# A change to a kernel

A Trainium2 kernel in raw Bass. Each change is traced through the code before it is run; then its result is given, and at the end why.

## The inputs

The reference program's inputs, by name, type and shape:

~~~text
L0_attn_a_x: float32 [8, 1024, 256]
L0_attn_a_delta_W: float32 [256, 256]
L0_attn_a_delta_b: float32 [256]
L0_attn_a_B_W: float32 [16, 256]
L0_attn_a_B_b: float32 [16]
L0_attn_a_C_W: float32 [16, 256]
L0_attn_a_C_b: float32 [16]
L0_attn_a_A_log: float32 [256, 16]
L0_attn_a_dt_bias: float32 [256]
L0_attn_a_tau: float32 [16]
L0_attn_a_Wi_W: float32 [16, 256]
L0_attn_a_Wi_b: float32 [16]
L0_attn_a_Wr_W: float32 [16, 16]
L0_attn_a_sel_W: float32 [256, 16]
L0_attn_a_sel_b: float32 [256]
L0_attn_a_h0: float32 [1, 16]
L0_attn_b_Wq: float32 [256, 256]
L0_attn_b_Wk: float32 [256, 256]
L0_attn_b_Wv: float32 [256, 256]
L0_attn_b_Wf: float32 [16, 256]
L0_attn_b_Wg1: float32 [16, 256]
L0_attn_b_Wg2: float32 [256, 16]
L0_attn_b_ln_w: float32 [256]
L0_attn_b_Wo: float32 [256, 256]
L0_ffn_Wr: float32 [256, 8]
L0_ffn_W1: float32 [8, 256, 1024]
L0_ffn_W2: float32 [8, 1024, 256]
~~~

## The kernel

This version passes the check below. Parts that the changes do not touch are left out, as marked.

~~~python
from contextlib import ExitStack
import numpy as np
import concourse.bass as bass
from concourse import mybir
ALU = mybir.AluOpType
ACT = mybir.ActivationFunctionType
AX = mybir.AxisListType
F32 = mybir.dt.float32
BF16 = mybir.dt.bfloat16
U32 = mybir.dt.uint32
P = 128
B, S, D = 8, 1024, 256
T = B * S
NT = T // P
TB = S // P
DC = D // P
NS = 16
E, FF = 8, 1024
FC = FF // P
CAP = int(1.25 * T / E)
FILL = 3
SLOTS = E * CAP + P
H, HD = 16, 16
HALF = 512
DT = 0.1
EPS = 1e-5
NEG = -1e30
def until(eng, sem, value):
    eng.wait_ge(sem, value + 1)
def until_moved(eng, sem, value):
    eng.wait_ge(sem, value)
class Tally:
    def __init__(self, sem, base=0):
        self.sem, self.base, self.n = sem, base, 0
    def inc(self, ins, k=1):
        ins.then_inc(self.sem, k)
        self.n += k
        return ins
    def here(self):
        return self.base + self.n
def link(eng, tally, ins):
    tally.inc(ins)
    until(eng, tally.sem, tally.here())
class Waits:
# ... lines 45 to 49 left out
    def link(self, tally, ins):
        tally.inc(ins)
        self.ge(tally.sem, tally.here())
class Mem:
# ... lines 54 to 56 left out
    def sb(self, name, shape, dt=F32):
        return self.stack.enter_context(self.nc.sbuf_tensor(self.tag + name, shape, dt))
    def ps(self, name, shape=(P, HALF), dt=F32):
        return self.stack.enter_context(self.nc.psum_tensor(self.tag + name, list(shape), dt))
    def sem(self, name, moved=False):
        self.sems.append(self.nc.alloc_semaphore(self.tag + name))
        if not moved:
            self.ordinary.append(self.sems[-1])
        return self.sems[-1]
    def start(self):
        for s in self.ordinary:
            self.nc.sync.sem_inc(s, 1)
        self.nc.all_engine_barrier()
    def clear(self):
        if self.sems:
            self.nc.clear_and_free_semaphores(self.sems)
            self.nc.all_engine_barrier()
def start_loads(nc, g, dram, s_x, s_ident):
# ... lines 75 to 77 left out
    nc.sync.dma_start(g.ident[:, :], dram["ident"]).then_inc(s_ident, 16)
def start_fill(nc, dram, zero, s_z, s_fill):
    rows = SLOTS // P
# ... lines 81 to 83 left out
    for k in range(rows // FILL):
        nc.sync.dma_start(view[:, k * FILL * D:(k + 1) * FILL * D], zero[:, :]).then_inc(s_fill, 16)
def norm_stats(nc, g, tag, s_x=None, s_ident=None):
    with ExitStack() as stack:
# ... lines 88 to 90 left out
        s_dv, s_ve, s_y0 = m.sem("s_dv"), m.sem("s_ve"), m.sem("s_y0")
        m.start()
        with nc.Block() as block:
            @block.vector
            def _(v):
                c = Tally(s_dv)
                for b in range(B):
                    if s_x:
                        until(v, s_x[b], 16)
                    with v.Fori(TB // 4 * b, TB // 4 * (b + 1)) as i:
                        for j in range(4):
                            v.bn_stats(st[:, bass.ds(4 * i + j, 1), :], g.xres[:, bass.ds(4 * i + j, 1), :]).then_inc(s_dv, 1)
# ... lines 103 to 122 left out
            def _(a):
                a.preload_act_table_set("natural_log_exp_and_others")
                until(a, s_ve, 1)
                a.activation(ln[:, :], ve[:, :], ACT.Ln).then_inc(s_dv, 1)
                until(a, s_dv, NT + 7)
                a.activation(y0[:, :], ln[:, :], ACT.Exp, scale=-0.5).then_inc(s_y0, 1)
def norm_tile(v, g, out, i):
    return v.tensor_scalar(out, g.xres[:, bass.ds(i, 1), :], g.mean[:, bass.ds(i, 1)], g.rstd[:, bass.ds(i, 1)],
                           ALU.subtract, ALU.mult)
def ssm_layer(nc, g, dram):
    with ExitStack() as stack:
# ... lines 134 to 156 left out
        ones = m.sb("ones", [P, 1])
        tsum = m.sb("tsum", [P, 1])
        flag = m.sb("flag", [1, 1], U32)
        xn = [m.sb(f"xn{j}", [P, D]) for j in range(2)]
# ... lines 161 to 180 left out
        ring = [m.ps(f"ring{j}") for j in range(2)]
# ... lines 182 to 184 left out
        s_dv, s_xn, s_tp, s_use, s_free = m.sem("s_dv"), m.sem("s_xn"), m.sem("s_tp"), m.sem("s_use"), m.sem("s_free")
# ... lines 186 to 234 left out
        with nc.Block() as block:
# ... lines 236 to 240 left out
            def _(pe):
# ... lines 242 to 244 left out
                nc.tensor.matmul(misc[1][0:1, 0:1], tsum[:, :], ones[:, :], start=True, stop=True).then_inc(s_pre, 1)
                until(pe, s_flag, 1)
                def prepare(b, par):
# ... lines 248 to 251 left out
                    def turn(jp):
                        bank = use(T0 + jp, max(jp - 1, 0))
                        for jj in range(2):
# ... lines 255 to 258 left out
                            last.then_inc(s_tp, 1)
# ... lines 260 to 327 left out
            def _(a):
                a.preload_act_table_set("natural_log_exp_and_others")
                until(a, s_w, 16 * len(loads))
                a.activation(absA[:, :, :], alog[:, :, :], ACT.Exp).then_inc(s_prep, 1)
                def prepare(b, par):
# ... lines 333 to 342 left out
                    def signal():
                        until(a, s_use, b * 8 + 1)
                        a.activation(nh[0][:, :], misc[UZ % 2][0:NS, 0:1], ACT.Exp, scale=2.0 / S, bias=bias2[:, :]).then_inc(s_z, 1)
# ... lines 346 to 354 left out
                    def steps(q):
                        c, h = q // 2, q % 2
                        ps = misc[(UD + q) % 2]
# ... lines 358 to 363 left out
                        a.activation(ab[:, q % 2, :], ps[:, :], ACT.Abs, bias=db[:, c:c + 1]).then_inc(s_free, 1)
# ... lines 365 to 368 left out
                    def b_and_c(h):
# ... lines 370 to 372 left out
                        a.activation(parts[:, h * HALF:(h + 1) * HALF], misc[(UB + h) % 2][0:96, :], ACT.Identity, bias=bcb[:, :]).then_inc(s_bcv, 1)
# ... lines 374 to 384 left out
                def states(b, par, after):
                    until(a, s_dl, b * 4 + 4)
                    for n in range(NS):
                        for q in range(4):
# ... lines 389 to 392 left out
                            a.activation(bcs[:, n % 2, w, h * HALF:(h + 1) * HALF], ring[q % 2][:, :], ACT.Copy).then_inc(s_ev, 1)
                        for c in range(DC):
                            until(a, s_h, b * 2 * NS + max(2 * (n - 1) + c + 1, 0))
                            a.activation(Ad[:, c, :], delta2[par][:, c, :], ACT.Exp, scale=negA[:, c, n:n + 1]).then_inc(s_ad, 1)
                        after(n)
                def output(b):
                    def copy_y():
                        until(a, s_y, (b + 1) * 2 * NS)
                        for c in range(DC):
                            for h in range(2):
                                a.activation(ysb[:, c, h * HALF:(h + 1) * HALF], yps[:, c, h, :], ACT.Copy).then_inc(s_yev, 1)
# ... lines 404 to 408 left out
            def _(v):
# ... lines 410 to 423 left out
                v.tensor_reduce(tsum[:, :], tiny[:, :, :], AX.XY, ALU.add).then_inc(s_prep, 1)
# ... lines 425 to 434 left out
                pre = c.n
                def prepare(b, par):
                    xs, delta, parts = xs2[par], delta2[par], parts2[par]
                    PER = 24
                    c = Tally(s_dv, pre + b * PER)
                    def norm(jp):
                        for j in (2 * jp, 2 * jp + 1):
                            if j >= 2:
                                until(v, s_tp, b * TB + j - 1)
                            norm_tile(v, g, xn[j % 2][:, :], b * TB + j).then_inc(s_xn, 1)
                    def mean():
                        until(v, s_free, prep_base(b) + 4)
                        v.tensor_reduce(gcs[:, :], gp[:, :, :], AX.X, ALU.add).then_inc(s_gc, 1)
# ... lines 448 to 461 left out
                    def softplus(q):
# ... lines 463 to 468 left out
                        dl = delta[:, q // 2, (q % 2) * HALF:(q % 2 + 1) * HALF]
                        v.tensor_tensor(dl, dl, d_, ALU.add).then_inc(s_dl, 1)
                        if q == 3:
                            assert c.n <= PER
                            v.sem_inc(s_dv, PER - c.n)
                    def split():
                        for h in range(2):
                            until(v, s_bcv, b * 2 + h + 1)
                            v.tensor_tensor(br[:, h, :], bcv[:, h, :], parts[:, h * HALF:(h + 1) * HALF], ALU.subtract).then_inc(s_rest, 1)
                    def split_last():
                        for h in range(2):
                            until(v, s_low, b * 2 + h + 1)
                            pt = parts[64:96, h * HALF:(h + 1) * HALF]
                            v.tensor_tensor(pt, br[64:96, h, :], pt, ALU.subtract).then_inc(s_pt, 1)
                    todo = [lambda jp=jp: norm(jp) for jp in range(4)] + [mean, signal, select]
                    todo += [lambda k=k: softplus(k) for k in range(4)] + [split, split_last]
                    return dict(enumerate(todo))
                def states(b, par, after):
                    xs, delta = xs2[par], delta2[par]
# ... lines 488 to 515 left out
                            until(v, s_h, k + ch + 1)
                            until(v, s_y, b * 2 * NS + max(2 * (n - 1) + ch + 1, 0))
                            v.scalar_tensor_tensor(hc[:, ch, :], hh[:, ch, :], invA[:, ch, n:n + 1], Cn, ALU.mult, ALU.mult).then_inc(s_hc, 1)
                        after(n)
                def output(b):
                    def add(jp):
                        until(v, s_yt, b * 4 + jp + 1)
                        xr = g.xres[:, bass.ds(b * TB + 2 * jp, 2), :]
                        v.tensor_tensor(xr, xr, misc[jp % 2][:, :].rearrange("p (j d) -> p j d", j=2), ALU.add).then_inc(s_free, 1)
                    return {jp: lambda jp=jp: add(jp) for jp in range(4)}
                run(v, prepare, states, output,
# ... lines 527 to 559 stand in the diff
            def _(sp):
                for out, src in loads:
                    sp.dma_start(out, src).then_inc(s_w, 16)
# ... lines 563 to 658 stand in the diff
    NK = PAIR * NB
    BT = BLK // P
    ET = CAP // P
    with ExitStack() as stack:
        m = Mem(nc, stack, tag)
        rows = [m.sb(f"rows{q}", [P, ET, D]) for q in range(PAIR)]
        out = [m.sb(f"out{q}", [P, ET, D]) for q in range(PAIR)]
        xT = [m.sb(f"xT{q}", [P, DC, BLK]) for q in range(2)]
        h = [m.sb(f"h{q}", [P, FC, BLK]) for q in range(2)]
        psX = [m.ps(f"psX{q}") for q in range(2)]
        psH = [m.ps(f"psH{q}") for q in range(4)]
        psO = [m.ps(f"psO{q}") for q in range(2)]
# ... lines 671 to 674 left out
        with nc.Block() as block:
            @block.sync
            def _(sp):
                view = lambda t, e: dram[t][bass.ds(e * CAP, CAP), :].rearrange("(p j) d -> p j d", j=ET)
# ... lines 679 to 685 left out
                with sp.Fori(0, E // PAIR - 1) as it:
# ... lines 687 to 691 left out
                for q in range(PAIR):
                    store(E - PAIR + q, q)
                for q in range(PAIR):
                    until(sp, s_out[q], 16 * E // PAIR)
            @block.tensor
            def _(pe):
                with pe.Fori(0, E // PAIR) as it:
                    def turn(k):
# ... lines 700 to 702 left out
                        for j in range(BT):
                            for c in range(DC):
                                last = nc.tensor.transpose(psX[k % 2][:, c * BLK + j * P:c * BLK + (j + 1) * P],
                                                           rows[q][:, (k % NB) * BT + j, c * P:(c + 1) * P], g.ident[:, :])
                        last.then_inc(s_t, 1)
                    def up(k):
# ... lines 709 to 711 left out
                        for f in range(FC):
# ... lines 713 to 715 left out
                            for c in range(DC):
                                last = nc.tensor.matmul(bank[:, half * BLK:(half + 1) * BLK], w1[q][:, c, f * P:(f + 1) * P],
                                                        xT[k % 2][:, c, :], start=(c == 0), stop=(c == DC - 1))
# ... lines 719 to 748 left out
            def _(v):
                with v.Fori(0, E // PAIR) as it:
                    def copy_turned(k):
                        until(v, s_t, it * NK + k + 1)
                        until(v, s_m1, it * NK * 4 + max(4 * (k - 1), 0))
                        v.tensor_copy(xT[k % 2][:, :, :], psX[k % 2][:, :].rearrange("p (c t) -> p c t", c=DC)).then_inc(s_x, 1)
# ... lines 755 to 766 left out
def combine(nc, g, dram, tag, out):
    U = 8
    NI = NT // (2 * U)
    with ExitStack() as stack:
        m = Mem(nc, stack, tag)
        at = [m.sb(f"at{j}", [P, 1], U32) for j in range(2 * U)]
        got = [m.sb(f"got{j}", [P, D]) for j in range(2 * U)]
        t = [m.sb(f"t{j}", [P, D]) for j in range(2 * U)]
        s_at, s_use, s_t, s_a, s_tick = (m.sem(n) for n in ("s_at", "s_use", "s_t", "s_a", "s_tick"))
# ... lines 776 to 778 left out
        with nc.Block() as block:
# ... lines 780 to 788 left out
            def _(p_):
                w = Waits(p_, s_tick)
                with p_.Fori(0, NI) as it:
                    for j in range(2 * U):
# ... lines 793 to 795 left out
                        p_.indirect_dma_start(got[j][:, :], None, dram["eout"],
                                              bass.IndirectOffsetOnAxis(ap=at[j][:, :], axis=0)).then_inc(s_get[j], 16)
            @block.vector
            def _(v):
                def slots(it, group):
                    for j in range(group * U, group * U + U):
                        v.tensor_copy(at[j][:, :], g.gidx[:, bass.ds(it * 2 * U + j, 1)]).then_inc(s_at, 1)
                def add(it, group):
# ... lines 804 to 807 left out
                    for j in js:
                        norm_tile(v, g, t[j][:, :], i[j]).then_inc(s_t, 1)
                    for j in js:
                        until(v, s_t, i[j] + 1)
                        v.scalar_tensor_tensor(t[j][:, :], t[j][:, :], g.nk[:, bass.ds(i[j], 1)], x[j], ALU.mult, ALU.add).then_inc(s_a, 1)
                    for j in js:
                        until(v, s_a, i[j] + 1)
                        until_moved(v, s_get[j], it * 16 + 16)
                        v.scalar_tensor_tensor(x[j], got[j][:, :], g.fe[:, bass.ds(i[j], 1)], t[j][:, :], ALU.mult, ALU.add).then_inc(s_use, 1)
# ... lines 817 to 824 left out
def load_expert(sp, dram, w1, w2, sem, e):
    sp.dma_start(w1[:, :, :], dram["W1"][bass.ds(e * D, D), :].rearrange("(c p) f -> p c f", p=P)).then_inc(sem, 16)
    sp.dma_start(w2[:, :, :], dram["W2"][bass.ds(e * FF, FF), :].rearrange("(c p) f -> p c f", p=P)).then_inc(sem, 16)
def moe_layer(nc, g, dram, tag, s_fill=None, out=None):
# ... lines 829 to 842 left out
        self.sem, self.per = sem, per
# ... lines 844 to 868 left out
def gla_layer(nc, g, dram):
    C, G, HP = TB, 4, 32
    HG = H // G
    with ExitStack() as stack:
# ... lines 873 to 882 left out
        later = m.sb("later", [P, HALF], BF16)
# ... lines 884 to 887 left out
        xn = [xn2[j // 2][:, j % 2, :] for j in range(4)]
# ... lines 889 to 955 left out
        s_w, s_pre, s_dv, s_split, s_tick, s_pre8, s_ln = (m.sem(n) for n in ("s_w", "s_pre", "s_dv", "s_split", "s_tick", "s_chunk", "s_ln"))
# ... lines 957 to 962 left out
        flat = lambda t: t[:, :, :].rearrange("p a b -> p (a b)")
        m.start()
        with nc.Block() as block:
# ... lines 966 to 970 left out
            def _(pe):
                until(pe, s_w, 16 * len(loads))
                until(pe, s_pre, 1)
                with pe.Fori(0, B) as b:
                    fill = lambda name: banks.fill(pe, b, name)
                    for jp in range(4):
                        bank = fill(f"x{jp}")
                        for jj in range(2):
                            e_xn.wait(pe, b, 2 * jp + jj)
# ... lines 980 to 1090 left out
                    for jp in range(4):
                        bank = fill(f"n{jp}")
                        for jj in range(2):
                            e_on.wait(pe, b, 2 * jp + jj)
# ... lines 1095 to 1107 left out
            def _(a):
                with a.Fori(0, B) as b:
                    read = lambda name: banks.read(a, b, name)
                    for jp in range(4):
# ... lines 1112 to 1114 left out
                        a.activation(xnT[:, :, jp * 256:(jp + 1) * 256], bank[:, :].rearrange("p (c t) -> p c t", c=DC),
                                     ACT.Copy).then_inc(e_xT.sem, 1)
# ... lines 1117 to 1120 left out
                    a.activation(zc[:, :], bank[:, 0:C * H], ACT.Copy).then_inc(e_zc.sem, 1)
# ... lines 1122 to 1124 left out
                    for h in range(2):
                        bank = read(f"g{h}")
                        a.activation(g1T[:, h * HALF:(h + 1) * HALF], bank[0:HD, :], ACT.Copy).then_inc(e_g1.sem, 1)
# ... lines 1128 to 1130 left out
                    a.activation(ze[:, :], za[:, :], ACT.Exp, scale=-1.0).then_inc(e_ze.sem, 1)
# ... lines 1132 to 1145 left out
                    a.activation(nl[:, :], n2[:, :], ACT.Ln, scale=float(2 ** 20)).then_inc(e_nl.sem, 1)
                    e_nl.wait(a, b, 0)
                    a.activation(ny[:, :], nl[:, :], ACT.Exp, scale=-0.5).then_inc(e_ny.sem, 1)
                    bank = read("Fn")
                    e_kt.wait_all_before(a, b)
                    a.activation(Ft[:, :], bank[:, C * H:2 * C * H], ACT.Copy).then_inc(e_Ft.sem, 1)
                    a.activation(eF[:, :], bank[:, 0:C * H], ACT.Exp).then_inc(e_Ft.sem, 1)
                    a.activation(dec[:, :], bank[:, C * H:2 * C * H], ACT.Exp).then_inc(e_Ft.sem, 1)
                    for h in range(2):
# ... lines 1155 to 1157 left out
                        a.activation(ftv[:, :], bank[0:96, :], ACT.Copy).then_inc(e_ftv.sem, 1)
                        e_ftv.wait(a, b, h)
                        banks.released(a, f"FT{h}")
                        if h == 0:
                            e_dF.wait(a, b, 0)
                            a.activation(wk[:, :], dF[:, :], ACT.Exp).then_inc(e_wk.sem, 1)
                    def negate(h):
                        e_FP.wait(a, b, h)
                        a.activation(FN[:, h * HALF:(h + 1) * HALF], FP[:, h * HALF:(h + 1) * HALF], ACT.Copy, scale=-1.0).then_inc(e_FN.sem, 1)
                    def copies(c):
                        for name, out, e in (("qT", qT, e_qT), ("kT", kT, e_kT)):
# ... lines 1169 to 1171 left out
                            a.activation(out[c % 3][:, :, :], bank[:, :].rearrange("p (g t) -> p g t", g=G), ACT.Copy).then_inc(e.sem, 1)
                            e.wait(a, b, c)
                            banks.released(a, f"{name}{c}")
                    def copy_intra(c):
# ... lines 1176 to 1178 left out
                        a.activation(oT[:, :], bank[:, :], ACT.Copy).then_inc(e_oT.sem, 1)
# ... lines 1180 to 1183 left out
                    for c in range(C):
                        if c + 1 < C:
                            copies(c + 1)
                        for q in range(G):
# ... lines 1188 to 1193 left out
                            a.activation(Dg[q % 2][:, :, :], bank[:, :].rearrange("p (h t) -> p h t", h=HG), ACT.Exp).then_inc(e_D.sem, 1)
# ... lines 1195 to 1204 left out
                    a.activation(by[:, :], bl[:, :], ACT.Exp, scale=-0.5).then_inc(e_by.sem, 1)
                    for jp in range(4):
# ... lines 1207 to 1209 left out
                        a.activation(onT[jp % 2][:, :], bank[:, :], ACT.Copy).then_inc(e_onT.sem, 1)
# ... lines 1211 to 1213 left out
            def _(p_):
                w = Waits(p_, s_tick)
                with p_.Fori(0, B) as b:
                    w.ge(e_wk.sem, b + 1)
                    w.ge(e_kp.sem, b + 1)
                    def spread(c):
                        w.ge(e_qT.sem, b * C + c + 1)
                        for q in range(G):
# ... lines 1222 to 1224 left out
                            p_.tensor_tensor(Qd[q], qT[c % 3][:, q, :].unsqueeze(1).broadcast_to([P, HG, P]),
                                             hmask[:, :].unsqueeze(2).broadcast_to([P, HG, P]), ALU.mult).then_inc(e_Qd.sem, 1)
                    spread(0)
                    for c in range(C):
                        if c >= 2:
                            w.ge(e_U.sem, b * C + c - 1)
                        wide = wk[:, c * H:(c + 1) * H].unsqueeze(2).broadcast_to([P, H, HD])
                        p_.tensor_tensor(ktil[c % 2][:, :, 0:HD], kpad[:, c * H:(c + 1) * H, 0:HD], wide, ALU.mult).then_inc(e_kt.sem, 1)
# ... lines 1233 to 1235 left out
            def _(v):
# ... lines 1237 to 1248 left out
                pre = c0.n
                PER = 8
                with v.Fori(0, B) as b:
                    t_ = Tally(s_dv, pre + b * PER)
                    read = lambda name: banks.read(v, b, name)
                    for j in range(C):
                        if j >= 4:
                            banks.read(v, b, f"x{(j - 4) // 2}")
                        norm_tile(v, g, xn[j % 4], b * TB + j).then_inc(e_xn.sem, 1)
# ... lines 1258 to 1282 left out
                    wide = f[:, :].rearrange("p (c h) -> p c h", c=C).unsqueeze(2).broadcast_to([P, C, 3, H])
                    v.tensor_copy(f3[:, :, :, 0:H], wide).then_inc(e_f3.sem, 1)
# ... lines 1285 to 1290 left out
                    v.tensor_tensor(kpad[:, :, 0:HD], kpad[:, :, 0:HD], rn[:, :].unsqueeze(2).broadcast_to([P, C * H, HD]), ALU.mult).then_inc(e_kp.sem, 1)
                    bank = read("Fn")
                    e_Ft.wait(v, b, 2)
                    v.tensor_tensor(dF[:, :], Ft[:, :], bank[:, 0:C * H], ALU.subtract).then_inc(e_dF.sem, 1)
# ... lines 1295 to 1297 left out
                    for h in range(2):
# ... lines 1299 to 1304 left out
                        v.tensor_tensor(fp[64:96, :], r[64:96, :], fp[64:96, :], ALU.subtract).then_inc(e_FP.sem, 1)
                        e_FP.wait(v, b, h)
                    def out_of(c):
# ... lines 1308 to 1314 left out
                        v.scalar_tensor_tensor(og[:, c, :], gt[:, c, :], 1.0, flat(t1), ALU.add, ALU.mult).then_inc(e_og.sem, 1)
# ... lines 1316 to 1318 left out
                    for c in range(C):
# ... lines 1320 to 1331 left out
                        t8.inc(v.tensor_tensor(Um[:, :, :], bank[:, 0:D].rearrange("p (h k) -> p h k", h=H),
                                               bmask[:, :].rearrange("p (h k) -> p h k", h=H), ALU.mult))
                        link(v, t8, v.tensor_tensor(Sd[:, :, :], St[c % 2][:, :, :],
                                                    dec[:, c * H:(c + 1) * H].unsqueeze(2).broadcast_to([P, H, HD]), ALU.mult))
# ... lines 1336 to 1344 left out
                    u = Tally(s_ln, b * 10)
                    u.inc(v.tensor_tensor(bdm[:, :], bst[:, :, 1], bst[:, :, 4], ALU.subtract))
                    u.inc(v.tensor_tensor(bq[:, :], bst[:, :, 1], bst[:, :, 4], ALU.add))
                    link(v, u, v.tensor_tensor(bve[:, :], bst[:, :, 2], bst[:, :, 5], ALU.add))
                    u.inc(v.tensor_scalar(bmean[:, :], bq[:, :], 0.5, None, ALU.mult))
# ... lines 1350 to 1357 left out
                    for c in range(C):
                        v.tensor_scalar(og[:, c, :], og[:, c, :], bmean[:, c:c + 1], brs[:, c:c + 1], ALU.subtract, ALU.mult).then_inc(e_on.sem, 1)
                    for jp in range(4):
                        bank = read(f"W{jp}")
                        xr = g.xres[:, bass.ds(b * TB + 2 * jp, 2), :]
# ... lines 1363 to 1367 left out
def hybrid_program(nc, dram, phases=("ssm", "ffn", "gla", "ffn2")):
    with ExitStack() as stack:
        m = Mem(nc, stack, "g_")
        g = Globals()
        g.xres = m.sb("xres", [P, NT, D])
        g.mean = m.sb("mean", [P, NT])
        g.rstd = m.sb("rstd", [P, NT])
        g.ident = m.sb("ident", [P, P])
        g.gidx = m.sb("gidx", [P, NT], U32)
        g.fe = m.sb("fe", [P, NT])
        g.nk = m.sb("nk", [P, NT])
        dram["slots"] = nc.dram_tensor("slots", (SLOTS, D), F32).ap()
        dram["eout"] = nc.dram_tensor("eout", (E * CAP, D), F32).ap()
        s_x = [m.sem(f"s_x{b}") for b in range(B)]
        s_ident, s_z, s_fill = m.sem("s_ident"), m.sem("s_z"), m.sem("s_fill")
        m.start()
        last = phases[-1]
        def is_last(phase):
            return dram["out"] if phase == last else None
        start_loads(nc, g, dram, s_x, s_ident)
        with nc.sbuf_tensor("zero", [P, FILL * D], F32) as zero:
            start_fill(nc, dram, zero, s_z, s_fill)
            norm_stats(nc, g, "n1_", s_x, s_ident)
            if "ssm" in phases:
                ssm_layer(nc, g, dram)
            if "ffn" in phases:
                moe_layer(nc, g, dram, "f1", s_fill, is_last("ffn"))
        if "gla" in phases:
            norm_stats(nc, g, "n3_")
            gla_layer(nc, g, dram)
        if "ffn2" in phases:
            moe_layer(nc, g, dram, "f2", None, is_last("ffn2"))
        if last in ("ssm", "gla"):
            store(nc, g, dram["out"])
def store(nc, g, out):
    with ExitStack() as stack:
        m = Mem(nc, stack, "st_")
        s_out = m.sem("s_out")
        m.start()
        with nc.Block() as block:
            @block.sync
            def _(sp):
                sp.dma_start(out.rearrange("(i p) d -> p i d", p=P), g.xres[:, :, :]).then_inc(s_out, 16)
                until(sp, s_out, 16)
def constants():
    rep = np.zeros((96, 2 * NS, P), np.float32)
    for n in range(2 * NS):
        for part in range(3):
            rep[32 * part + n, n, :] = 1
    reset = np.ones((P, E, NT), np.float32)
    reset[:, :, 0] = 0
    tri = np.triu(np.ones((P, P), np.float32))
    heads = np.zeros((96, H, P), np.float32)
    for h in range(H):
        heads[[h, 32 + h, 64 + h], h, :] = 1
    later = np.where(np.arange(P)[:, None] > np.arange(P)[None, :], np.float32(NEG), np.float32(0))
    bmask = np.zeros((4, 32, 4, 4, HD), np.float32)
    for h in range(4):
        bmask[h, :, :, h, :] = 1
    hmask = (np.arange(P)[:, None] // 32 == np.arange(4)[None, :]).astype(np.float32)
    bits = lambda w: (np.ascontiguousarray(w, np.float32).view(np.uint32) >> 16).astype(np.uint16)
    return {"trif": tri, "onef": np.ones((P, P), np.float32), "identb": bits(np.eye(P)),
            "later": bits(np.tile(later, (1, 4))), "heads": bits(heads.reshape(96, -1)), "bmask": bmask.reshape(P, D), "hmask": hmask,
            "tri": bits(tri), "oneb": bits(np.ones((P, P))), "reset": reset.reshape(P, E * NT),
            "jrow": np.tile(np.arange(E, dtype=np.float32), (P, 1)),
            "trash": (E * CAP + np.arange(P, dtype=np.float32))[:, None],
            "ident": np.eye(P, dtype=np.float32), "rep": bits(rep.reshape(96, -1))}
def layout(i):
    a = {k: np.asarray(v) for k, v in i.items()}
    A, L = "L0_attn_a_", "L0_attn_b_"
    tr = lambda w: np.ascontiguousarray(w.T)
    by_chunk = lambda w: np.ascontiguousarray(w.reshape(DC, P).T)
    d = {"x": a[A + "x"].reshape(T, D), "dWT": tr(a[A + "delta_W"]),
         "bcT": np.ascontiguousarray(np.tile(np.concatenate([a[A + "B_W"], a[A + "C_W"]], 0).T, (1, 3))),
         "bcb": np.ascontiguousarray(np.tile(np.concatenate([a[A + "B_b"], a[A + "C_b"]]), 3)[:, None]),
         "delta_b": by_chunk(a[A + "delta_b"]), "dt_bias": by_chunk(a[A + "dt_bias"]), "A_log": a[A + "A_log"],
         "WiT": tr(a[A + "Wi_W"]), "Wi_b": a[A + "Wi_b"][:, None], "WrT": tr(a[A + "Wr_W"]), "h0": tr(a[A + "h0"]),
         "tau": a[A + "tau"][:, None], "selWT": tr(a[A + "sel_W"]), "sel_b": by_chunk(a[A + "sel_b"])}
    F = "L0_ffn_"
    d.update({"Wr": a[F + "Wr"], "W1": a[F + "W1"].reshape(E * D, FF), "W2": a[F + "W2"].reshape(E * FF, D)})
    d.update({"Wqkv": np.concatenate([a[L + "Wq"], a[L + "Wk"], a[L + "Wv"]], 0).T.copy(), "WfT": tr(a[L + "Wf"]),
              "Wg1T": tr(a[L + "Wg1"]), "Wg2T": tr(a[L + "Wg2"]), "WoT": tr(a[L + "Wo"]), "ln_w": by_chunk(a[L + "ln_w"])})
    d.update(constants())
    return d
PHASES = ("ssm", "ffn", "gla", "ffn2")
def kernel(**inputs):
# ... lines 1454 to 1456 left out
    arrays, dram = {}, {}
    for name, a in layout(inputs).items():
        arrays[f"in_{name}"] = a
        dram[name] = nc.dram_tensor(f"in_{name}", a.shape, mybir.dt.from_np(a.dtype), kind="ExternalInput").ap()
# ... lines 1461 to 1463 left out
    return r.results[0]["out_x"].reshape(B, S, D)
~~~

## The check

Each version is built for the chip and then run in the instruction-level simulator with its race detector on. The run must end, and the outputs must be finite and agree with the reference within bounds. A version can fail by a data race, a semaphore race, a deadlock, NaN or inf, wrong values, a read of memory that it has not written, or a refusal by the build. The simulator fills memory that was never written with NaN and refuses most reads of bytes that still belong to an earlier tile. The race detector takes semaphore waits and drains, with what follows from them, as order. Queue order serves between TensorE's matmuls and transposes, except in the row-tile case below; on another engine it does not order a compute instruction's write after an earlier compute instruction's read, whatever the distance. It also counts as data races, when nothing orders them, two engines on one PSUM bank and 32-partition quadrant, reads included; two matmuls from different row tiles of one tiling mode into one bank and quadrant; and two Pool instructions in which different Q7 cores both read or both write the same 16 partitions, the cores being counted from each operand's start partition. A wait on an engine's compute instruction covers its earlier compute instructions. Most reads of SBUF or PSUM bytes last written under another tensor's name are refused, padding included.

## Change 1, to the kernel above

~~~diff
--- before.py
+++ after.py
@@ -527,33 +527,35 @@
                     {0: [("y", 0), ("y", 1)], 1: [("y", 2), ("y", 3), ("p", 0)], 2: [("p", 1)], 3: [("p", 2)], 4: [("p", 3)], 5: [("p", 4)],
                      6: [("p", 5)], 7: [("p", 6)], 9: [("p", 7)], 10: [("p", 8)], 11: [("p", 9)], 12: [("p", 10)], 13: [("p", 11)], 14: [("p", 12)]})
 def route(nc, g, dram, tag, s_fill=None):
-    U = 4
+    U = 8
+    NG = NT // U
     with ExitStack() as stack:
         m = Mem(nc, stack, tag)
         Wr = m.sb("Wr", [P, DC, E])
         tri = m.sb("tri", [P, P], BF16)
         oneb = m.sb("oneb", [P, P], BF16)
         jrow = m.sb("jrow", [P, 1, E])
-        reset = m.sb("reset", [P, E * NT])
+        reset = m.sb("reset", [P, E * U])
         trash = m.sb("trash", [P, 1])
-        xn = [m.sb(f"xn{j}", [P, D]) for j in range(U)]
-        xT = [m.sb(f"xT{j}", [P, D]) for j in range(U)]
-        lg, d, ex, cnd, posm = (m.sb(n, [P, NT, E]) for n in ("lg", "d", "ex", "cnd", "posm"))
-        ohb = m.sb("ohb", [P, NT, E], BF16)
-        tot, pre = m.sb("tot", [P, E, NT]), m.sb("pre", [P, E, NT])
+        xn = [m.sb(f"xn{j}", [P, D]) for j in range(2 * U)]
+        at = [m.sb(f"at{j}", [P, 1], U32) for j in range(2 * U)]
+        xT = [m.sb(f"xT{j}", [P, HALF]) for j in range(U // 2)]
+        d, ex, cnd, posm = (m.sb(n, [P, U, E]) for n in ("d", "ex", "cnd", "posm"))
+        ohb = m.sb("ohb", [P, U, E], BF16)
+        tot, pre = m.sb("tot", [P, E, U]), m.sb("pre", [P, E, U])
+        carry = m.sb("carry", [P, E])
         mx, mn, idx, ssum, pos1, kept, slot, gf, tr = (
-            m.sb(n, [P, NT]) for n in ("mx", "mn", "idx", "ssum", "pos1", "kept", "slot", "gf", "tr"))
-        sidx = m.sb("sidx", [P, NT], U32)
-        row = [m.sb(f"row{j}", [P, D]) for j in range(2 * U)]
-        at = [m.sb(f"at{j}", [P, 1], U32) for j in range(2 * U)]
-        psT = [m.ps(f"psT{j}") for j in range(U)]
-        psL = [m.ps(f"psL{j}") for j in range(U)]
+            m.sb(n, [P, U]) for n in ("mx", "mn", "idx", "ssum", "pos1", "kept", "slot", "gf", "tr"))
+        sidx = m.sb("sidx", [P, U], U32)
+        psT = [m.ps(f"psT{j}") for j in range(U // 2)]
+        psL = [m.ps(f"psL{j}") for j in range(2)]
+        psC = [m.ps(f"psC{j}") for j in range(2)]
         s_w, s_xn, s_tp, s_xT, s_lp, s_lg = (m.sem(n) for n in ("s_w", "s_xn", "s_tp", "s_xT", "s_lp", "s_lg"))
-        s_dv, s_d, s_ex, s_oh, s_cum, s_row, s_tick = (m.sem(n) for n in ("s_dv", "s_d", "s_ex", "s_oh", "s_cum", "s_row", "s_tick"))
+        s_dv, s_ex, s_oh, s_cum, s_row, s_tick = (m.sem(n) for n in ("s_dv", "s_ex", "s_oh", "s_cum", "s_row", "s_tick"))
         s_sc = [m.sem(f"s_sc{j}", moved=True) for j in range(2)]
         loads = [(Wr[:, :, :], dram["Wr"].rearrange("(c p) e -> p c e", p=P)), (tri[:, :], dram["tri"].bitcast(BF16)),
-                 (oneb[:, :], dram["oneb"].bitcast(BF16)), (jrow[:, 0, :], dram["jrow"]), (reset[:, :], dram["reset"]),
-                 (trash[:, :], dram["trash"])]
+                 (oneb[:, :], dram["oneb"].bitcast(BF16)), (jrow[:, 0, :], dram["jrow"]),
+                 (reset[:, :], dram["reset"][:, 0:E * U]), (trash[:, :], dram["trash"])]
         m.start()
         with nc.Block() as block:
             @block.sync
@@ -563,96 +565,113 @@
             @block.tensor
             def _(pe):
                 until(pe, s_w, 16 * len(loads))
-                with pe.Fori(0, NT // U) as it:
-                    for j in range(U):
-                        until(pe, s_xn, it * U + j + 1)
-                        until(pe, s_xT, it * U)
-                        for c in range(DC):
-                            last = nc.tensor.transpose(psT[j][:, c * P:(c + 1) * P], xn[j][:, c * P:(c + 1) * P], g.ident[:, :])
-                        last.then_inc(s_tp, 1)
-                    for j in range(U):
-                        until(pe, s_xT, it * U + j + 1)
-                        until(pe, s_lg, it * U)
-                        for c in range(DC):
-                            last = nc.tensor.matmul(psL[j][:, 0:E], xT[j][:, c * P:(c + 1) * P], Wr[:, c, :], start=(c == 0), stop=(c == DC - 1))
+                with pe.Fori(0, NG // 2) as it:
+                    for par in range(2):
+                        n = it * 2 + par
+                        for jp in range(U // 2):
+                            until(pe, s_xn, n * U + 2 * jp + 2)
+                            until(pe, s_xT, n * (U // 2))
+                            for jj in range(2):
+                                for c in range(DC):
+                                    last = nc.tensor.transpose(psT[jp][:, jj * D + c * P:jj * D + (c + 1) * P],
+                                                               xn[par * U + 2 * jp + jj][:, c * P:(c + 1) * P], g.ident[:, :])
+                            last.then_inc(s_tp, 1)
+                        if par == 0:
+                            until(pe, s_lg, it * 2)
+                        for j in range(U):
+                            until(pe, s_xT, n * (U // 2) + j // 2 + 1)
+                            for c in range(DC):
+                                last = nc.tensor.matmul(psL[par][:, j * E:(j + 1) * E], xT[j // 2][:, (j % 2) * D + c * P:(j % 2) * D + (c + 1) * P],
+                                                        Wr[:, c, :], start=(c == 0), stop=(c == DC - 1))
                         last.then_inc(s_lp, 1)
-                until(pe, s_oh, 1)
-                flat = ohb[:, :, :].rearrange("p i e -> p (i e)")
-                nc.tensor.matmul(psT[0][:, :], tri[:, :], flat, start=True, stop=True)
-                nc.tensor.matmul(psT[1][:, :], oneb[:, :], flat, start=True, stop=True).then_inc(s_cum, 1)
+                        until(pe, s_oh, n + 1)
+                        flat = ohb[:, :, :].rearrange("p i e -> p (i e)")
+                        nc.tensor.matmul(psC[par][:, 0:U * E], tri[:, :], flat, start=True, stop=True)
+                        nc.tensor.matmul(psC[par][:, U * E:2 * U * E], oneb[:, :], flat, start=True, stop=True).then_inc(s_cum, 1)
             @block.scalar
             def _(a):
-                with a.Fori(0, NT // U) as it:
-                    for j in range(U):
-                        until(a, s_tp, it * U + j + 1)
-                        until(a, s_lp, it * U)
-                        a.activation(xT[j][:, :], psT[j][:, 0:D], ACT.Copy).then_inc(s_xT, 1)
-                until(a, s_d, 1)
-                a.activation(ex[:, :, :], d[:, :, :], ACT.Exp).then_inc(s_ex, 1)
+                with a.Fori(0, NG // 2) as it:
+                    for par in range(2):
+                        n = it * 2 + par
+                        until(a, s_lp, n)
+                        for jp in range(U // 2):
+                            until(a, s_tp, n * (U // 2) + jp + 1)
+                            a.activation(xT[jp][:, :], psT[jp][:, :], ACT.Copy).then_inc(s_xT, 1)
+                        until(a, s_lg, n + 1)
+                        a.activation(ex[:, :, :], d[:, :, :], ACT.Exp).then_inc(s_ex, 1)
             @block.gpsimd
             def _(p_):
                 w = Waits(p_, s_tick)
                 if s_fill:
                     w.ge(s_fill, 16 * (SLOTS // P // FILL))
-                with p_.Fori(0, NT // (2 * U)) as it:
+                with p_.Fori(0, NG // 2) as it:
                     for j in range(2 * U):
                         w.ge(s_row, it * 2 * U + j + 1)
                         p_.indirect_dma_start(dram["slots"], bass.IndirectOffsetOnAxis(ap=at[j][:, :], axis=0),
-                                              row[j][:, :], None).then_inc(s_sc[j // U], 16)
+                                              xn[j][:, :], None).then_inc(s_sc[j // U], 16)
                 for q in range(2):
                     until_moved(p_, s_sc[q], 16 * NT // 2)
             @block.vector
             def _(v):
-                with v.Fori(0, NT // U) as it:
+                PER = 21
+                wide = lambda t: t[:, :].unsqueeze(2).broadcast_to([P, U, E])
+                fl = lambda t: t[:, :, :].rearrange("p e i -> p (e i)")
+                def norm(n, par):
                     for j in range(U):
-                        until(v, s_tp, it * U)
-                        norm_tile(v, g, xn[j][:, :], it * U + j).then_inc(s_xn, 1)
+                        norm_tile(v, g, xn[par * U + j][:, :], n * U + j).then_inc(s_xn, 1)
+                def group(n, par, send_before, last=False):
+                    c = Tally(s_dv, 1 + n * PER)
+                    cols = bass.ds(n * U, U)
+                    until(v, s_lp, n + 1)
+                    scores = psL[par][:, 0:U * E].rearrange("p (i e) -> p i e", e=E)
+                    link(v, c, v.tensor_reduce(mx[:, :], scores, AX.X, ALU.max))
+                    v.tensor_tensor(d[:, :, :], scores, wide(mx), ALU.subtract).then_inc(s_lg, 1)
+                    until(v, s_lg, n + 1)
+                    link(v, c, v.tensor_scalar(cnd[:, :, :], d[:, :, :], 0.0, -float(E), ALU.is_ge, ALU.mult))
+                    link(v, c, v.tensor_tensor(cnd[:, :, :], cnd[:, :, :], jrow[:, :, :].broadcast_to([P, U, E]), ALU.add))
+                    link(v, c, v.tensor_reduce(mn[:, :], cnd[:, :, :], AX.X, ALU.min))
+                    v.tensor_tensor(ohb[:, :, :], cnd[:, :, :], wide(mn), ALU.is_equal).then_inc(s_oh, 1)
+                    c.inc(v.tensor_scalar(idx[:, :], mn[:, :], float(E), None, ALU.add))
+                    if not last:
+                        if send_before is not None:
+                            until_moved(v, s_sc[1 - par], send_before)
+                        norm(n + 1, 1 - par)
+                    until(v, s_ex, n + 1)
+                    link(v, c, v.tensor_reduce(ssum[:, :], ex[:, :, :], AX.X, ALU.add))
+                    link(v, c, v.reciprocal(ssum[:, :], ssum[:, :]))
+                    until(v, s_cum, n + 1)
+                    within = psC[par][:, 0:U * E].rearrange("p (i e) -> p i e", e=E)
+                    whole = psC[par][:, U * E:2 * U * E].rearrange("p (i e) -> p e i", e=E)
+                    link(v, c, v.tensor_copy(tot[:, :, :], whole))
+                    link(v, c, v.tensor_tensor(tot[:, :, 0], tot[:, :, 0], carry[:, :], ALU.add))
+                    link(v, c, v.tensor_tensor_scan(fl(pre), reset[:, :], fl(tot), 0.0, ALU.mult, ALU.add))
+                    link(v, c, v.tensor_copy(carry[:, :], pre[:, :, U - 1]))
+                    link(v, c, v.tensor_tensor(pre[:, :, :], pre[:, :, :], whole, ALU.subtract))
+                    link(v, c, v.tensor_tensor(posm[:, :, :], within, pre[:, :, :].rearrange("p e i -> p i e"), ALU.add))
+                    link(v, c, v.tensor_tensor(posm[:, :, :], posm[:, :, :], ohb[:, :, :], ALU.mult))
+                    link(v, c, v.tensor_reduce(pos1[:, :], posm[:, :, :], AX.X, ALU.add))
+                    c.inc(v.tensor_scalar(kept[:, :], pos1[:, :], float(CAP), None, ALU.is_le))
+                    link(v, c, v.tensor_scalar(slot[:, :], pos1[:, :], float(CAP), -1.0, ALU.min, ALU.add))
+                    v.tensor_scalar(g.nk[:, cols], kept[:, :], -1.0, 1.0, ALU.mult, ALU.add)
+                    v.tensor_tensor(g.fe[:, cols], kept[:, :], ssum[:, :], ALU.mult)
+                    link(v, c, v.scalar_tensor_tensor(gf[:, :], idx[:, :], float(CAP), slot[:, :], ALU.mult, ALU.add))
+                    v.tensor_copy(g.gidx[:, cols], gf[:, :])
+                    link(v, c, v.tensor_scalar(tr[:, :], gf[:, :], -1.0, trash[:, :], ALU.mult, ALU.add))
+                    link(v, c, v.tensor_tensor(tr[:, :], tr[:, :], g.nk[:, cols], ALU.mult))
+                    assert c.n == PER - 1
+                    link(v, c, v.tensor_tensor(sidx[:, :], tr[:, :], gf[:, :], ALU.add))
                     for j in range(U):
-                        until(v, s_lp, it * U + j + 1)
-                        v.tensor_copy(lg[:, bass.ds(it * U + j, 1), :], psL[j][:, 0:E]).then_inc(s_lg, 1)
-                until(v, s_lg, NT)
+                        v.tensor_copy(at[par * U + j][:, :], sidx[:, j:j + 1]).then_inc(s_row, 1)
                 until(v, s_w, 16 * len(loads))
-                c = Tally(s_dv)
-                wide = lambda t: t[:, :].unsqueeze(2).broadcast_to([P, NT, E])
-                link(v, c, v.tensor_reduce(mx[:, :], lg[:, :, :], AX.X, ALU.max))
-                v.tensor_tensor(d[:, :, :], lg[:, :, :], wide(mx), ALU.subtract).then_inc(s_d, 1)
-                until(v, s_d, 1)
-                link(v, c, v.tensor_scalar(cnd[:, :, :], d[:, :, :], 0.0, -float(E), ALU.is_ge, ALU.mult))
-                link(v, c, v.tensor_tensor(cnd[:, :, :], cnd[:, :, :], jrow[:, :, :].broadcast_to([P, NT, E]), ALU.add))
-                link(v, c, v.tensor_reduce(mn[:, :], cnd[:, :, :], AX.X, ALU.min))
-                v.tensor_tensor(ohb[:, :, :], cnd[:, :, :], wide(mn), ALU.is_equal).then_inc(s_oh, 1)
-                c.inc(v.tensor_scalar(idx[:, :], mn[:, :], float(E), None, ALU.add))
-                until(v, s_ex, 1)
-                link(v, c, v.tensor_reduce(ssum[:, :], ex[:, :, :], AX.X, ALU.add))
-                link(v, c, v.reciprocal(ssum[:, :], ssum[:, :]))
-                until(v, s_cum, 1)
-                link(v, c, v.tensor_copy(tot[:, :, :], psT[1][:, :].rearrange("p (i e) -> p e i", e=E)))
-                fl = lambda t: t[:, :, :].rearrange("p e i -> p (e i)")
-                link(v, c, v.tensor_tensor_scan(fl(pre), reset[:, :], fl(tot), 0.0, ALU.mult, ALU.add))
-                link(v, c, v.tensor_tensor(pre[:, :, :], pre[:, :, :], tot[:, :, :], ALU.subtract))
-                link(v, c, v.tensor_tensor(posm[:, :, :], psT[0][:, :].rearrange("p (i e) -> p i e", e=E),
-                                           pre[:, :, :].rearrange("p e i -> p i e"), ALU.add))
-                link(v, c, v.tensor_tensor(posm[:, :, :], posm[:, :, :], ohb[:, :, :], ALU.mult))
-                link(v, c, v.tensor_reduce(pos1[:, :], posm[:, :, :], AX.X, ALU.add))
-                c.inc(v.tensor_scalar(kept[:, :], pos1[:, :], float(CAP), None, ALU.is_le))
-                link(v, c, v.tensor_scalar(slot[:, :], pos1[:, :], float(CAP), -1.0, ALU.min, ALU.add))
-                c.inc(v.tensor_scalar(g.nk[:, :], kept[:, :], -1.0, 1.0, ALU.mult, ALU.add))
-                c.inc(v.tensor_tensor(g.fe[:, :], kept[:, :], ssum[:, :], ALU.mult))
-                link(v, c, v.scalar_tensor_tensor(gf[:, :], idx[:, :], float(CAP), slot[:, :], ALU.mult, ALU.add))
-                c.inc(v.tensor_copy(g.gidx[:, :], gf[:, :]))
-                link(v, c, v.tensor_scalar(tr[:, :], gf[:, :], -1.0, trash[:, :], ALU.mult, ALU.add))
-                link(v, c, v.tensor_tensor(tr[:, :], tr[:, :], g.nk[:, :], ALU.mult))
-                link(v, c, v.tensor_tensor(sidx[:, :], tr[:, :], gf[:, :], ALU.add))
-                def send(it, j):
-                    v.tensor_copy(at[j][:, :], sidx[:, bass.ds(it * 2 * U + j, 1)]).then_inc(s_dv, 1)
-                    norm_tile(v, g, row[j][:, :], it * 2 * U + j).then_inc(s_row, 1)
-                for j in range(2 * U):
-                    send(0, j)
-                with v.Fori(1, NT // (2 * U)) as it:
-                    for j in range(2 * U):
-                        if j % U == 0:
-                            until_moved(v, s_sc[j // U], it * (16 * U))
-                        send(it, j)
+                v.memset(carry[:, :], 0.0).then_inc(s_dv, 1)
+                norm(0, 0)
+                group(0, 0, None)
+                group(1, 1, 16 * U)
+                with v.Fori(1, NG // 2 - 1) as it:
+                    group(it * 2, 0, it * (16 * U))
+                    group(it * 2 + 1, 1, it * (16 * U) + 16 * U)
+                group(NG - 2, 0, (NG // 2 - 1) * 16 * U)
+                group(NG - 1, 1, None, last=True)
 def experts(nc, g, dram, tag, w1, w2, s_w):
     BLK, PAIR = 256, 2
     NB = CAP // BLK
~~~

### Trace

1. The diff, hunk by hunk.
- Header: `U` goes from 4 to 8, and `NG = NT // U` is new.
- Buffers: `reset` becomes `[P, E * U]`. There are 16 `xn`, 16 `at`, and 4 `xT` of 512 columns. The per-expert tensors shrink to one group. `carry` is new; `lg` and `row` go.
- PSUM: `psT` x4, `psL` x2, `psC` x2. Semaphore `s_d` goes.
- Loads: `reset` now takes `dram["reset"][:, 0:E * U]`.
- TensorE: transposes, scores and count matmuls per group, with `par` as parity.
- ScalarE: copies and Exp per group.
- Pool: scatters straight from `xn[j]`.
- VectorE: `norm`, `group`, a running `carry`, peeled first and last groups.

2. Sizes. T = 8192, NT = 64, U = 8, NG = 8, E = 8, CAP = 1280. PSUM is 4 + 2 + 2 = 8 one-bank tensors, the 8 banks the Trainium skill's PSUM page gives, and the same number as before. In SBUF, `xn` is 16 KiB and `xT` 8 KiB per partition, while `row` (8 KiB), the four-tile `xn` and `xT`, and the NT-wide tensors go. No pressure is added.

3. TensorE counts. Can a transpose overwrite `psT` early? `until(pe, s_xT, n * (U // 2))` requires 4n copies, all of groups before n. The `xn` wait is n*8 + 2jp + 2, and `norm` increments 8 per group, so group 0 waits for 2, 4, 6, 8 and group 7 ends at 64. The line `last.then_inc(s_lp, 1)` stands at the `par` level, hence once per group, which matches `until(v, s_lp, n + 1)`. Closed.

4. Bank reuse. `psL[0]` at n = 2 waits `s_lg` 2, so groups 0 and 1 have been read; `psL[1]` at n = 3 is covered by the same wait. `psC[par]` at group n follows `until(pe, s_oh, n + 1)`, and that VectorE increment comes after the reads of group n-2. The eight score groups in one bank run one after another, each with its own start, so clearing bits of a finished group loses nothing. The two `psC` matmuls are single and use disjoint columns. All four transposes fill different columns of `psT[jp]`. Closed by the sequential loops.

5. ScalarE. `until(a, s_lp, n)` frees `xT` after group n-1's matmuls. Exp of group n waits `s_lg` n+1, which VectorE raises after its `ssum` of n-1 has read `ex`. `d` is rewritten in group n+1 only after VectorE waited `s_ex` n+1. Closed.

6. Is `xn` reused before its scatter has read it? Group 1 calls `until_moved(v, s_sc[0], 128)` before `norm(2, 0)`: eight scatters of group 0 at 16 each. Group 2 (it = 1) waits `s_sc[1]` for 128, group 3 waits `s_sc[0]` for 256, and group 6 waits `s_sc[1]` for 384, that is groups 1, 3 and 5. The scatters of the next group on that semaphore need `s_row` increments that come after the wait, so no later DMA can fill the count. The same waits cover `at`. TensorE's reads of group n-1 are covered by `s_lp`. The final Pool wait is 512 = 32 * 16 on each. Closed.

7. Can the order stall? VectorE group n raises `s_oh`, then waits for scatters of group n-1, whose `s_row` increments were made already. It then raises `s_xn` for n+1 and waits `s_cum`, which TensorE can reach from `s_oh`. No cycle appears.

8. VectorE tally. Increments: mx 1, cnd 2 and 3, mn 4, idx 5, ssum 6 and 7, tot 8 and 9, scan 10, carry 11, pre 12, posm 13 and 14, pos1 15, kept 16, slot 17, gf 18, tr 19 and 20, then `assert c.n == PER - 1` with 20 and sidx 21. The base `1 + n * PER` accounts for the memset. The uncounted `g.nk`, `g.fe` and `g.gidx` writes are each followed by a linked instruction on the same engine. `carry` is written by the memset before the first read. Closed.

9. Operand legality. `pre - whole` and `within + pre` each have one PSUM input, as the PSUM page demands. `tot` is taken by copy. Closed.

10. The scan. `tensor_tensor_scan(fl(pre), reset[:, :], fl(tot), 0.0, ALU.mult, ALU.add)` runs over e-major columns, 8 tiles per expert, so state = reset * state + tot. For an independent count per expert, `reset` must be zero at columns 0, 8, 16, ..., 56. What does the load put there? `constants()` has `reset = np.ones((P, E, NT), ...)`, `reset[:, :, 0] = 0` and `reset.reshape(P, E * NT)`. Its zeros stand at columns 0, 64, 128, and so on, a stride of NT = 64. The slice `[:, 0:E * U]` is columns 0 to 63, exactly expert 0's row of the old layout: one zero, then 63 ones. Neither hunk touches `constants()`.

11. Group 0 by hand. Suppose experts 0 and 1 receive a and b tokens. `pre[:, 0, 7]` = a, correct. At column 8 the multiplier is 1, so `pre[:, 1, 0]` = a + `tot[1, 0]`, and `pre[:, 1, 7]` = a + b instead of b. Expert 7 ends near all 1024 tokens of the group. `carry` takes these sums, so group 1 adds them again: expert 1's new scan contains carry[0] + carry[1] plus its own counts, and the excess compounds through eight groups.

12. Consequence. `pos1` for experts 1 to 7 is too large; around 1000 tokens per expert are expected in a balanced route, against CAP 1280. Expert 7 begins group 1 with a carry near 1024, and adds earlier experts' carries as well, so it is over 1280 almost at once. `kept` becomes 0 for many tokens that should be kept, `g.fe` is 0 and `g.nk` is 1 for them, and their output is the normalised input rather than the expert result.

13. Does something else fail before the comparison? `slot` is clamped by min(CAP) - 1 and `pos1` is at least 1, so `gf` stays inside E*CAP. Dropped rows go to trash rows E*CAP + p, inside SLOTS. The sums stay finite and integral. Unused slot rows hold the fill or earlier finite rows. No NaN or bad address follows.

14. Weighing. The synchronisation, banks, tallies and operands close on the printed lines. The sliced `reset` has the wrong period on every schedule and in both expert layers, so experts inherit each other's counts. The forecast is a finished run with finite but wrong outputs.

Verdict before the run: it gives wrong values (chance of passing: 3 in 100).

### Result

The version failed with a data race.

~~~text
RaceCondition: Single-core race (core 0)
WRITE(slots) without proper synchronization with prior op WRITE(slots) that updates f1r_s_sc1 to 16, but this WRITE only waited on f1r_s_sc1 >= 0 since its last clear or decrement (33 increments before that are not counted). Both are SDMA packets (numbered per (queue, engine) ring, over the whole run, in the order their producers registered them): prior is packet #8 on SWDGE queue 0 (qPoolDynamic) engine 0; current is packet #9 on SWDGE queue 0 (qPoolDynamic) engine 0: same ring (engine 0), but no packet from #8 up to (not including) #9 carries DMB or WB, and a bit on the later packet itself o [cut]
Prior Instruction I-8878 :  PL DMACopy out=[dt.float32@slots_set:[[256, 10368], [1, 256]]] in=[dt.float32@f1r_xn8_set:[[256, 128], [1, 256]], dt.uint32@f1r_at8_set:[[1, 128], [1, 1]], R[Pool_last_index_8876]] queue=qPoolDynamic mode=Copy oob_is_err=True cce_op=AluOpType.bypass single_packet=False ant_dge_precooked=False  update:S[f1r_s_sc1]+=16
Current Instruction I-8885 :  PL DMACopy out=[dt.float32@slots_set:[[256, 10368], [1, 256]]] in=[dt.float32@f1r_xn9_set:[[256, 128], [1, 256]], dt.uint32@f1r_at9_set:[[1, 128], [1, 1]], R[Pool_last_index_8883]] queue=qPoolDynamic mode=Copy oob_is_err=True cce_op=AluOpType.bypass single_packet=False ant_dge_precooked=False  update:S[f1r_s_sc1]+=16
~~~

## Trying a fix

Step 10's wrong `reset` period is the fault. The inflated counts drop rows already in group 1: I-8878 (`f1r_xn8`) and I-8885 (`f1r_xn9`), both unwaited on `f1r_s_sc1`, likely write one trash row, E*CAP + p. The load must take U columns per expert. The message is cut.

~~~diff
--- before.py
+++ after.py
@@ -556,5 +556,6 @@
         loads = [(Wr[:, :, :], dram["Wr"].rearrange("(c p) e -> p c e", p=P)), (tri[:, :], dram["tri"].bitcast(BF16)),
                  (oneb[:, :], dram["oneb"].bitcast(BF16)), (jrow[:, 0, :], dram["jrow"]),
-                 (reset[:, :], dram["reset"][:, 0:E * U]), (trash[:, :], dram["trash"])]
+                 (reset[:, :].rearrange("p (e i) -> p e i", e=E), dram["reset"].rearrange("p (e i) -> p e i", e=E)[:, :, 0:U]),
+                 (trash[:, :], dram["trash"])]
         m.start()
         with nc.Block() as block:
~~~

The patched load puts zeros at columns 0, 8, ..., 56, so each expert's scan restarts and `carry` holds only its own count. Drops fall back to those of the passing kernel. The number of loads is unchanged. The new risk is that the scatters of two groups, 16 tiles, can now be unordered, against 8 tiles before; two genuine drops on one partition there would race again. The other counts and banks close. Chance of passing: 87 in 100.

The patched version passed the check.

The pass confirms that the load caused the race, as no other line was patched. It does not name the row or count real drops, and the patched version was not run on a chip. The patch cures the fault and gives up nothing of the change. The cause says "must take U columns per expert", but zeros every `U` columns made in `constants()` would serve too. The try's 16 unordered tiles are only those of groups 6 and 7: every other group n from 1 on raises its `s_row` after VectorE has waited for the scatters of group n-1, so there only the 8 tiles of one group are unordered.

## Why change 1 failed

The Trainium skill's DMA page says that two DMAs through one engine are not ordered in their writes, even in one queue; only a wait on the first's completion semaphore orders them. Kept tokens never share a row, since an expert's positions only grow. Before the change, correct counts likely protected the scatters. On a chip the collision is harmless in the printed code, since experts read only the first `E * CAP` rows, but the bad counts give wrong outputs.

The trace in hindsight. Steps 10 to 12 found the root, though step 12 follows mainly expert 7, where in a balanced route experts 3 to 7 already overflow in group 1: expert 3 starts near 768 + 384 + 512 = 1664. Step 13 asked whether something else fails before the comparison, and missed the race. Its sentence "Dropped rows go to trash rows E*CAP + p, inside SLOTS." is true, but the step checked only bounds and finiteness and did not ask whether two scatters share such a row. The address depends only on the partition, and the Pool loop issues scatters with waits on `s_row`, none on the preceding scatter's `s_sc`. Step 6 tested the scatters only for reuse of `xn` and `at`, never for their destination. Step 14 therefore put the value comparison first. Its statement that the synchronisation closes was false for the scatters' destination, and so was its forecast of a finished run. The original kernel has the same trash rows and also no wait between scatters within a half, likely with no two unordered scatters that dropped a token on one partition. The patched version keeps that dependence on the counts, and it passed.

To carry over. Follow scatter indices to the destination rows, above all when a change makes them wrong: if unordered scatters can share a row, such as a per-partition trash row, the race detector can stop the run before any value is compared.
